# A change to a kernel

A Trainium2 kernel in raw Bass. Each change is traced through the code before it is run; then its result is given, and at the end why.

## The inputs

The reference program's inputs, by name, type and shape:

~~~text
x: float32 [32, 32, 256]
ctx_1024: float32 [32, 257, 256]
L0_xattn_Wq: float32 [256, 256]
L0_xattn_bq: float32 [256]
L0_xattn_Wk: float32 [256, 256]
L0_xattn_bk: float32 [256]
L0_xattn_Wv: float32 [256, 256]
L0_xattn_bv: float32 [256]
L0_xattn_Wo: float32 [256, 256]
L0_xattn_bo: float32 [256]
L0_attn_qkv_w: float32 [256, 768]
L0_attn_qkv_b: float32 [768]
L0_attn_rq_w: float32 [256, 64]
L0_attn_rq_b: float32 [64]
L0_attn_rkv_w: float32 [256, 128]
L0_attn_rkv_b: float32 [128]
L0_attn_rout_w: float32 [64, 256]
L0_attn_rout_b: float32 [256]
L0_attn_out_w: float32 [256, 256]
L0_attn_out_b: float32 [256]
L0_attn_gl_w: float32 [16, 1]
L0_attn_gr_w: float32 [16, 1]
L0_ffn_ln1_w: float32 [256]
L0_ffn_ln1_b: float32 [256]
L0_ffn_w_qkv: float32 [256, 768]
L0_ffn_w_proj: float32 [256, 256]
L0_ffn_ln2_w: float32 [256]
L0_ffn_ln2_b: float32 [256]
L0_ffn_gate_w: float32 [256, 8]
L0_ffn_gate_b: float32 [8]
L0_ffn_w1: float32 [8, 256, 1024]
L0_ffn_w2: float32 [8, 1024, 256]
L1_xattn_Wq: float32 [256, 256]
L1_xattn_bq: float32 [256]
L1_xattn_Wk: float32 [256, 256]
L1_xattn_bk: float32 [256]
L1_xattn_Wv: float32 [256, 256]
L1_xattn_bv: float32 [256]
L1_xattn_Wo: float32 [256, 256]
L1_xattn_bo: float32 [256]
L1_attn_Wq: float32 [256, 1024]
L1_attn_Wkv: float32 [256, 2048]
L1_attn_Wo: float32 [1024, 256]
L1_attn_bo: float32 [256]
L1_attn_rel_emb: float32 [32, 16]
L1_ffn_ln1_weight: float32 [256]
L1_ffn_ln1_bias: float32 [256]
L1_ffn_ln2_weight: float32 [256]
L1_ffn_ln2_bias: float32 [256]
L1_ffn_qkv_weight: float32 [384, 256]
L1_ffn_proj_weight: float32 [256, 256]
L1_ffn_router_weight: float32 [16, 256]
L1_ffn_moe_w1: float32 [16, 512, 256]
L1_ffn_moe_w2: float32 [16, 256, 512]
~~~

## The kernel

This version passes the check below. Parts that the changes do not touch are left out, as marked.

~~~python
import concourse.bass as bass
from concourse import mybir
from contextlib import ExitStack
F32 = mybir.dt.float32
U32 = mybir.dt.uint32
I32 = mybir.dt.int32
ALU = mybir.AluOpType
ACT = mybir.ActivationFunctionType
AX = mybir.AxisListType
P = 128
D = 256
DK = D // P
SEQS, SEQ = 32, 32
TOK = SEQS * SEQ
TILES = TOK // P
SPT = P // SEQ
CTX = 257
HEADS = 16
HD = D // HEADS
HPG = 4
GROUPS = HEADS // HPG
# ... lines 22 to 33 left out
ROWS = {n: (i * D, D) for names in (("L0x_bo", "L0a_bo", "L0f_ln2_w", "L0f_ln2_b", "L0f_gate_b"),
                                    ("L1x_bo", "L1a_bo", "L1f_ln2_w", "L1f_ln2_b")) for i, n in enumerate(names)}
# ... lines 36 to 41 left out
for _name, _n in (("ident", P), ("qmask", HPG), ("scaled_qmask", HPG), ("vmask", HPG), ("fold", SEQ), ("own_batch", SEQS * 8),
                  ("group_mask", GROUPS), ("same_head", P), ("not_first", P), ("row_not_first", 1),
                  ("mask_L0a", SEQ), ("mask_L1f", SEQ), ("before", P), ("ones", P), ("countdown", 16),
# ... lines 45 to 49 left out
    def __init__(self, eng, sem, n=0):
        self.eng, self.sem, self.n = eng, sem, n
# ... lines 52 to 55 left out
def kernel_program(nc, io, out):
    ctx = ExitStack()
    with ctx:
        def sb(name, shape, dt=F32):
            return ctx.enter_context(nc.sbuf_tensor(name, shape, dt))
# ... lines 61 to 69 left out
        xw = sb("xw", [P, 4, DK, D])
# ... lines 71 to 89 left out
        def carve(region, sizes):
            at, got = 0, []
            for n in sizes:
                got.append(region[:, at:at + n])
                at += n
            return got
        zeros = sb("zeros", [P, D])
        zeros_set = sem("zeros_set")
        zeroed = sem("zeroed")
# ... lines 99 to 105 left out
        def shared_signals():
            started = {}
            def signal(name, total):
                if name not in shared:
                    shared[name] = [sem(name), 0]
                handle, count = shared[name]
                started[id(handle)] = count
# ... lines 113 to 119 stand in the diff
                + [DK * HPG * SEQ] * 2 + [D] * 2 + [32] * 2 + [P] * 2 + [DK * SEQS, DK * P, 4 * D])
            ctxT = [t.rearrange("p (k n) -> p k n", k=DK) for t in (ctx_a, ctx_b)]
            kT = [t.rearrange("p (k n) -> p k n", k=DK) for t in (kt_a, kt_b)]
            v = [t.rearrange("p (c n) -> p c n", c=2) for t in (v_a, v_b)]
            probs = [t.rearrange("p (g n) -> p g n", g=GROUPS) for t in (p_a, p_b)]
            probsT = [t.rearrange("p (c g n) -> p c g n", c=2, g=GROUPS) for t in (pt_a, pt_b)]
# ... lines 126 to 133 left out
            wq, wk, wv, wo = (xw[:, i] for i in range(4))
            signal, since = shared_signals()
            w_loaded = signal("xattn_w_loaded", 16 * len(weights))
# ... lines 137 to 169 left out
            x_done = signal("xattn_x_done", TILES // 2)
# ... lines 171 to 178 left out
            def steps(eng, step):
                step(0, 0, first=True)
                step(1, 1)
                with eng.Fori(1, SEQS // 2 - 1) as i:
                    step(2 * i, 0)
# ... lines 184 to 193 stand in the diff
                        eng.wait_ge(v_done, since(v_done) + b - 1)
                    eng.dma_start(ctxT[par], io["ctxT"][bass.ds(b, 1)].rearrange("o p k n -> p (o k) n")) \
                       .then_inc(ctx_loaded[par], 16)
                load(0, 0, after=False)
                load(1, 1, after=False)
# ... lines 199 to 201 left out
            def pool(eng):
# ... lines 203 to 206 left out
                for k in range(DK):
                    eng.tensor_copy(last_rep[:, k], last_ctx[:, k].unsqueeze(2).broadcast_to([P, SEQS, GROUPS])) \
# ... lines 209 to 213 left out
                def build_qbd(b, par, after=True):
                    if after:
                        eng.wait_ge(scores_done, since(scores_done) + 4 * b - 4)
                    eng.tensor_tensor(
                        qbd[par],
                        qT[:, :, bass.ds(b * SEQ, SEQ)].unsqueeze(2).broadcast_to([P, DK, HPG, SEQ]),
                        const("qmask").unsqueeze(1).unsqueeze(3).broadcast_to([P, DK, HPG, SEQ]),
                        ALU.mult).then_inc(qbd_ready, 1)
                eng.wait_ge(qT_ready, since(qT_ready) + 4)
                build_qbd(0, 0, after=False)
                def step(b, par, first=False, last=False):
                    if not last:
                        build_qbd(b + 1, 1 - par, after=not first)
# ... lines 227 to 229 left out
                    eng.tensor_tensor(
                        zlast[par].rearrange("p (i g) -> p i g", g=GROUPS),
                        probs[par][:, :, CTX - 1:CTX].rearrange("p g o -> p o g").broadcast_to([P, 8, GROUPS]),
                        const("own_batch")[:, bass.ds(8 * b, 8)].unsqueeze(2).broadcast_to([P, 8, GROUPS]),
                        ALU.mult).then_inc(z_ready, 1)
                steps(eng, step)
            def pe(eng):
# ... lines 237 to 244 left out
                eng.wait_ge(w_loaded, since(w_loaded) + 64)
# ... lines 246 to 292 left out
                def step(b, par, first=False, last=False):
# ... lines 294 to 297 left out
                    if not last:
# ... lines 299 to 303 left out
                    if not last:
# ... lines 305 to 343 left out
            def act(eng):
# ... lines 345 to 360 left out
                def out_feats(b, par, first=False):
                    eng.wait_ge(collapse_done, since(collapse_done) + b + 1)
                    for m in range(DK):
                        t = eng.activation(featT[:, m, bass.ds(b * SEQ, SEQ)], bank_oT[:, m], ACT.Identity,
                                           bias=col(f"{L}_bv", m))
                    t.then_inc(oT_ready, 1)
                def step(b, par, first=False, last=False):
# ... lines 368 to 377 left out
                    if not last:
# ... lines 379 to 383 left out
            def dve(eng):
                chain = Chain(eng, chain_sem, since(chain_sem))
                x_before(eng)
# ... lines 387 to 405 left out
                eng.tensor_tensor(vlast[0:32].rearrange("p (s g n) -> p s g n", s=4, g=GROUPS),
                                  bank[0:32, 0:2, :].rearrange("p a (b g n) -> p (a b) g n", b=2, g=GROUPS),
                                  const("group_mask")[0:32].unsqueeze(1).unsqueeze(3)
                                  .broadcast_to([32, 4, GROUPS, D // GROUPS]),
                                  ALU.mult).then_inc(vlast_ready, 1)
                def build_obd(b, par):
# ... lines 412 to 415 left out
                    for g in range(GROUPS):
                        t = eng.scalar_tensor_tensor(
# ... lines 418 to 420 left out
                            const("vmask").unsqueeze(2).broadcast_to([P, HPG, HD]), ALU.mult, ALU.mult)
                    t.then_inc(obd_ready, 1)
                def step(b, par, first=False, last=False):
# ... lines 424 to 435 left out
                    for c in range(2):
# ... lines 437 to 439 left out
                        eng.tensor_copy(probsT[par][:, c], bank_pT[c]).then_inc(pT_ready, 1)
# ... lines 441 to 446 left out
                for i in range(TILES // 2):
                    eng.wait_ge(proj_done, since(proj_done) + i + 1)
                    pair = x[:, 2 * i:2 * i + 2].rearrange("p c n -> p (c n)")
                    eng.tensor_tensor(pair, bank[:, i, :], pair, ALU.add).then_inc(x_done, 1)
# ... lines 451 to 457 stand in the diff
            var_ready = signal("norm_var_ready", 1)
            rstd_ready = signal("norm_rstd_ready", 1)
            done = signal("norm_done", TILES)
            def pool(eng):
                eng.wait_ge(constants_set, 1)
                eng.wait_ge(var_ready, since(var_ready) + 1)
                eng.tensor_tensor(rstd[:], vareps[:], minus_half[:], ALU.pow).then_inc(rstd_ready, 1)
            def dve(eng):
                chain = Chain(eng, chain_sem, since(chain_sem))
                before(eng)
                for c in range(TILES):
                    t = eng.bn_stats(stats[:, c], src[:, c])
                chain.link(t)
                for c in range(TILES):
                    t = eng.bn_aggr(moments[:, c], stats[:, c])
                chain.link(t)
                eng.tensor_scalar(vareps[:], moments[:, :, 1], EPS, None, ALU.add).then_inc(var_ready, 1)
                eng.wait_ge(rstd_ready, since(rstd_ready) + 1)
# ... lines 476 to 483 stand in the diff
            NG = GROUPS + (1 if latent else 0)
            LINKS = 5 if latent else 4
            NB = NG * SPT
            (hN, hT, hT4, kT, qbd, vbd, probs, probsT, oT) = carve(
# ... lines 488 to 510 left out
            w_loaded = sem(f"{L}_w_loaded")
# ... lines 512 to 533 left out
            x_done = signal("attn_x_done", TILES)
# ... lines 535 to 558 left out
            def steps(eng, step):
# ... lines 560 to 563 left out
                step(TILES - 1, last=True)
            def sp(eng):
                load_after(eng)
# ... lines 567 to 577 stand in the diff
                    eng.wait_ge(w_loaded, 16 * len(weights))
                    for k in range(DK):
                        for i in range(2):
                            eng.tensor_copy(
                                w_qkv[:, k, (i + 1) * D:(i + 2) * D].rearrange("p (g r d) -> p g r d", g=GROUPS, r=HPG),
# ... lines 583 to 588 stand in the diff
                if latent:
                    setup_ready(eng, L)
                    for w, v in ((gate_l, "L0a_gl"), (gate_r, "L0a_gr")):
                        eng.tensor_tensor(w, const("same_head"), col(v).broadcast_to([P, P]), ALU.mult) \
                           .then_inc(gate_w_ready, 1)
                stage_in(1)
                with eng.Fori(2, TILES) as c:
                    stage_in(c)
            def pe(eng):
                def transposes(c, first=False):
                    eng.wait_ge(hN_ready, since(hN_ready) + c + 1)
# ... lines 600 to 660 left out
                def weigh(c, first=False):
# ... lines 662 to 665 left out
                    for g in range(GROUPS):
                        r = (g % 2) * LAT
                        for j in range(SPT):
                            at = block_at(g, j) * SEQ
                            t = eng.matmul(bank_oT[r:r + LAT, g // 2, j * SEQ:(j + 1) * SEQ], vbd[:, j, g],
                                           probsT[:, at:at + SEQ], start=True, stop=True)
                    if latent:
                        for j in range(SPT):
                            at = block_at(GROUPS, j) * SEQ
                            t = eng.matmul(bank_lat[:, j * SEQ:(j + 1) * SEQ], r_vbd[:, j],
                                           probsT[:, at:at + SEQ], start=True, stop=True)
                    t.then_inc(pv_done, 1)
                def remote(c, first=False):
                    eng.wait_ge(oT_ready, since(oT_ready) + c + 1)
                    if not first:
                        eng.wait_ge(x_done, since(x_done) + c)
# ... lines 682 to 691 left out
                def output(c, first=False):
                    if latent:
                        eng.wait_ge(mixT_ready, c + 1)
                    else:
                        eng.wait_ge(oT_ready, since(oT_ready) + c + 1)
                        if not first:
                            eng.wait_ge(x_done, since(x_done) + c)
# ... lines 699 to 701 left out
                def step(c, first=False, second=False, last=False):
# ... lines 703 to 705 left out
                    if not last:
# ... lines 707 to 717 left out
                eng.wait_ge(w_loaded, 16 * len(weights))
# ... lines 719 to 809 left out
            def dve(eng):
                def softmax(c, first=False):
# ... lines 812 to 837 left out
                    eng.transpose(probsT, probs).then_inc(pT_ready, 1)
# ... lines 839 to 873 left out
                def add_output(c):
                    eng.wait_ge(out_done, since(out_done) + c + 1)
                    to = dst[:, bass.ds(c, 1)].rearrange("p o n -> p (o n)")
                    eng.tensor_tensor(to, bank_out, to, ALU.add).then_inc(x_done, 1)
# ... lines 878 to 896 left out
            def x_after(eng):
                eng.wait_ge(x_done, since(x_done) + TILES)
            return dict(sp=sp, pool=pool, pe=pe, act=act, dve=dve), x_after
        def experts_top1(L, tok, normed, wb, gate_w, gate_b, before):
            scr_in, scr_out = io["scratch_in0"], io["scratch_out0"]
            E, HID, NBLK = 8, 1024, TILES + 8 - 1
# ... lines 903 to 908 left out
            def small(name, shape, dt=F32):
                return sb(f"{L}_{name}", [P] + shape, dt)
# ... lines 911 to 921 left out
            owner = small("owner", [NBLK], I32)
# ... lines 923 to 943 left out
            x_done = sem(f"{L}_x_done")
# ... lines 945 to 948 left out
            def steps(eng, step):
# ... lines 950 to 952 left out
                step(NBLK - 1, last=True)
            def sp(eng):
                eng.dma_start(gw[:], gate_w).then_inc(gate_loaded, 16)
                def load(b, wait=True):
                    if wait:
                        eng.wait_ge(inT_done, b)
                    eng.dma_start(block_in, scr_in[bass.ds(b * P, P), :]).then_inc(in_loaded, 16)
# ... lines 960 to 963 left out
            def pool(eng):
                eng.wait_ge(zeroed, 32)
                for c in range(TILES):
                    eng.wait_ge(slot_ready, 1)
                    eng.indirect_dma_start(scr_in, bass.IndirectOffsetOnAxis(ap=slot[:, c:c + 1], axis=0),
                                           normed[:, c], None, bounds_check=NBLK * P - 1,
                                           oob_is_err=False).then_inc(scattered, 16)
                def keep(b):
                    eng.wait_ge(out_ready, b + 1)
                    eng.dma_start(scr_out[bass.ds(b * P, P), :], block_out).then_inc(out_kept, 16)
# ... lines 974 to 977 left out
                for c in range(TILES):
                    eng.indirect_dma_start(back[:, c], None, scr_out,
                                           bass.IndirectOffsetOnAxis(ap=slot[:, c:c + 1], axis=0),
                                           bounds_check=NBLK * P - 1, oob_is_err=False).then_inc(gathered[c // 4], 16)
            gathered = [sem(f"{L}_gathered{i}") for i in range(2)]
            def pe(eng):
# ... lines 984 to 999 left out
                eng.matmul(bank[:, 5, 0:TILES * E], const("before"), flat, start=True, stop=False,
# ... lines 1001 to 1007 left out
                def transpose_in(b, first=False):
                    eng.wait_ge(in_loaded, 16 * b + 16)
# ... lines 1010 to 1020 stand in the diff
                                           big[:, bass.ds(e * (DK * HID) + k * HID + i * 512, 512)],
                                           start=k == 0, stop=k == DK - 1)
                    t.then_inc(up_done, 1)
                def transpose_hidden(b, first=False):
                    eng.wait_ge(hid_ready, b + 1)
                    if not first:
                        eng.wait_ge(hidT_ready, b)
# ... lines 1028 to 1053 stand in the diff
                    eng.wait_ge(sT_done, i + 1)
                    eng.activation(hT[:, :, 2 * i * P:(2 * i + 2) * P].rearrange("p k (c n) -> p c k n", c=2),
                                   bank[:, i, :].rearrange("p (c k n) -> p c k n", c=2, k=DK),
# ... lines 1057 to 1068 left out
            def dve(eng):
                chain = Chain(eng, chain_sem)
                before(eng)
                chain.link(eng.tensor_tensor(normed, normed, w_norm.unsqueeze(1).broadcast_to([P, TILES, D]),
                                             ALU.mult))
                eng.tensor_tensor(normed, normed, b_norm.unsqueeze(1).broadcast_to([P, TILES, D]), ALU.add) \
# ... lines 1075 to 1077 left out
                chain.link(eng.tensor_tensor(logits[:], bank[:, 4, 0:TILES * E].rearrange("p (c e) -> p c e", e=E),
                                             gate_b.unsqueeze(1).broadcast_to([P, TILES, E]), ALU.add))
                chain.link(eng.tensor_reduce(best[:], logits[:], AX.X, ALU.max))
                chain.link(eng.tensor_tensor(onehot[:], logits[:], best[:].unsqueeze(2).broadcast_to([P, TILES, E]),
                                             ALU.is_equal))
                chain.link(eng.tensor_tensor(logits[:], onehot[:], const("countdown")[:, 8:16].unsqueeze(1)
                                             .broadcast_to([P, TILES, E]), ALU.mult))
                chain.link(eng.tensor_reduce(best[:], logits[:], AX.X, ALU.max))
                eng.tensor_tensor(onehot[:], logits[:], best[:].unsqueeze(2).broadcast_to([P, TILES, E]),
# ... lines 1087 to 1091 left out
                chain.link(eng.tensor_tensor(grid, count[:].unsqueeze(2).broadcast_to([P, E, TILES]),
                                             const("multiples").unsqueeze(1).broadcast_to([P, E, TILES]),
# ... lines 1094 to 1096 left out
                chain.link(eng.tensor_tensor(upto, n_blocks[:].unsqueeze(1).broadcast_to([P, E, E]),
# ... lines 1098 to 1100 left out
                chain.link(eng.tensor_tensor(ended, block_end[:].unsqueeze(1).broadcast_to([P, NBLK, E]),
                                             const("iota")[:, 0:NBLK].unsqueeze(2).broadcast_to([P, NBLK, E]),
                                             ALU.is_le))
                chain.link(eng.tensor_reduce(owner_f[:], ended, AX.X, ALU.add))
                eng.tensor_scalar(owner[:], owner_f[:], float(E - 1), None, ALU.min).then_inc(owner_ready, 1)
                chain.link(eng.tensor_tensor(block_end[:], block_end[:], n_blocks[:], ALU.subtract))
                chain.link(eng.tensor_scalar(block_end[:], block_end[:], float(P), None, ALU.mult))
                chain.link(eng.tensor_tensor(logits[:], bank[:, 5, 0:TILES * E].rearrange("p (c e) -> p c e", e=E),
                                             block_end[:].unsqueeze(1).broadcast_to([P, TILES, E]), ALU.add))
# ... lines 1110 to 1129 left out
                def step(b, first=False, last=False):
                    if not last:
# ... lines 1132 to 1136 left out
                for c in range(TILES):
                    if c % 4 == 0:
                        eng.wait_ge(gathered[c // 4], 16 * 4)
                    eng.tensor_tensor(x[:, c], x[:, c], back[:, c], ALU.add).then_inc(x_done, 1)
            def x_after(eng):
                eng.wait_ge(x_done, TILES)
            return dict(sp=sp, pool=pool, pe=pe, act=act, dve=dve), x_after
        def wide_attention(L, src, emb, before, load_after, banks_free):
# ... lines 1145 to 1151 left out
            probsT, rel_bias = carve(big[:, 28672:], [HEADS * P, HEADS * SEQ])
            probsT = probsT.rearrange("p (a n) -> p a n", a=HEADS)
# ... lines 1154 to 1160 left out
            w_loaded = sem(f"{L}_w_loaded")
            bias_added = sem(f"{L}_bias_added")
            blocks_cleared = sem(f"{L}_blocks_cleared")
# ... lines 1164 to 1179 left out
            x_done = sem(f"{L}_x_done")
# ... lines 1181 to 1186 left out
            def steps(eng, step):
# ... lines 1188 to 1190 left out
                step(TILES - 1, last=True)
            def sp(eng):
                load_after(eng)
                for dram, tile in ((w_rows("L1_attn_Wq"), wq), (w_rows("L1_attn_Wkv"), wkv),
                                   (io["L1_attn_Wo"].rearrange("(k p) n -> p k n", p=P), wo),
# ... lines 1196 to 1209 stand in the diff
                    stage_in(c)
            def pe(eng):
                eng.wait_ge(w_loaded, 80)
# ... lines 1213 to 1250 left out
                def weigh(c, first=False):
# ... lines 1252 to 1255 left out
                    for h in range(HEADS):
                        r = (h % 2) * WHD
                        t = eng.matmul(bank_oT[r:r + WHD, h // 2], v_w[:, h * WHD:(h + 1) * WHD],
                                       probsT[:, (h % 2) * 8 + h // 2], start=True, stop=True)
                    t.then_inc(pv_done, 1)
                def output(c, first=False):
                    eng.wait_ge(oT_ready, c + 1)
                    if not first:
                        eng.wait_ge(x_done, c)
# ... lines 1265 to 1288 left out
            def act(eng):
# ... lines 1290 to 1315 left out
                def step(c, first=False, last=False):
                    if not last:
# ... lines 1318 to 1320 left out
                    if not last:
# ... lines 1322 to 1326 left out
            def dve(eng):
                before(eng)
# ... lines 1329 to 1334 left out
                def softmax(c, first=False):
# ... lines 1336 to 1348 left out
                    eng.tensor_tensor(s3, s3, row_max[:].unsqueeze(2).broadcast_to([P, HEADS, SEQ]), ALU.subtract) \
# ... lines 1350 to 1353 left out
                    link(eng.tensor_tensor(s3, s3, inv_sum[:].unsqueeze(2).broadcast_to([P, HEADS, SEQ]), ALU.mult))
                    if first:
                        eng.wait_ge(blocks_cleared, 1)
                    else:
                        eng.wait_ge(pv_done, c)
                    for j in range(SPT):
                        own = slice(j * SEQ, (j + 1) * SEQ)
                        t = eng.transpose(probsT[own, :, own], s3[own])
                    t.then_inc(pT_ready, 1)
                def add_output(c):
                    eng.wait_ge(out_done, c + 1)
                    to = x[:, bass.ds(c, 1)].rearrange("p o n -> p (o n)")
                    eng.tensor_tensor(to, bank_out, to, ALU.add).then_inc(x_done, 1)
                def step(c, first=False, last=False):
                    if not first:
                        add_output(c - 1)
                    if not last:
                        softmax(c + 1)
                softmax(0, first=True)
# ... lines 1373 to 1380 stand in the diff
            E, HID, CAP, HALF = 16, 512, 160, 80
            ROWS_E = E * CAP
            KH = HID // P
# ... lines 1384 to 1390 left out
            back = [back1.rearrange("p (c n) -> p c n", c=TILES),
                    xw[:].rearrange("p i k n -> p (i k) n")]
            w_norm, b_norm = wb
            def small(name, shape, dt=F32):
                return sb(f"{L}_{name}", [P] + shape, dt)
# ... lines 1396 to 1407 left out
            w_loaded = sem(f"{L}_w_loaded")
# ... lines 1409 to 1430 left out
            x_done = sem(f"{L}_x_done")
# ... lines 1432 to 1434 left out
            def expert_rows(dram, e):
                return dram[bass.ds(e * CAP, CAP), :].rearrange("(i p) n -> p i n", p=HALF)
            def steps(eng, step):
# ... lines 1438 to 1440 left out
                step(E - 1, last=True)
            def sp_weights(eng):
                load_after(eng)
                eng.dma_start(gw[:], router).then_inc(gate_loaded, 16)
                for i, (name, k) in enumerate((("L1_ffn_w1T", DK), ("L1_ffn_w2T", KH))):
                    for e in range(0, E, 2):
                        at = i * 16384 + e * 1024
                        eng.dma_start(big[:, at:at + 2048].rearrange("p (e k n) -> p e k n", e=2, k=k),
                                      io[name][e:e + 2].rearrange("e (k p) n -> p e k n", p=P)).then_inc(w_loaded, 16)
            def sp(eng):
# ... lines 1451 to 1458 left out
            def pool(eng):
                eng.wait_ge(zeroed, 32)
                for i in range(2):
                    eng.wait_ge(slot_ready, i + 1)
                    for c in range(TILES):
                        eng.indirect_dma_start(scr_in, bass.IndirectOffsetOnAxis(ap=slot_to[i][:, c:c + 1], axis=0),
# ... lines 1465 to 1473 left out
                for c in range(TILES):
                    for i in range(2):
                        eng.indirect_dma_start(back[i][:, c], None, scr_out,
                                               bass.IndirectOffsetOnAxis(ap=slot_from[i][:, c:c + 1], axis=0),
                                               bounds_check=ROWS_E - 1,
                                               oob_is_err=False).then_inc(gathered[c // 4], 16)
            def pe(eng):
# ... lines 1481 to 1512 left out
                def up(e, first=False):
                    eng.wait_ge(inT_ready, e + 1)
                    eng.wait_ge(w_up_ready, e + 1)
                    for i in range(2):
                        if not first:
                            eng.wait_ge(hid_ready, 2 * e + i - 1)
                        for m in range(2):
                            at = (2 * i + m) * P
                            for k in range(DK):
                                t = eng.matmul(bank_up[i][:, m], w_up3[:, k, at:at + P], rows_inT[:, k],
                                               start=k == 0, stop=k == DK - 1)
                        t.then_inc(up_done, 1)
                def down(e, first=False):
                    if not first:
                        eng.wait_ge(out_ready, e)
                    for i in range(2):
                        for k in range(KH):
                            if i == 0 and k % 2 == 0:
                                eng.wait_ge(hid_ready, 2 * e + 1 + k // 2)
                            t = eng.matmul(bank_down[:, i], hidT[:, k, i * HALF:(i + 1) * HALF],
                                           big[:, bass.ds(e * (KH * D) + 16384 + k * D, D)],
                                           start=k == 0, stop=k == KH - 1)
                    t.then_inc(down_done, 1)
                def step(e, first=False, last=False):
                    if not last:
                        transpose_in(e + 1)
                    down(e, first=first)
                    if not last:
                        up(e + 1)
                eng.wait_ge(w_loaded, 16 * E)
                transpose_in(0, first=True)
                up(0, first=True)
# ... lines 1545 to 1563 left out
            def dve(eng):
                chain = Chain(eng, chain_sem)
                before(eng)
                setup_ready(eng, L)
                chain.link(eng.tensor_tensor(normed, normed, w_norm.unsqueeze(1).broadcast_to([P, TILES, D]),
                                             ALU.mult))
                eng.tensor_tensor(normed, normed, b_norm.unsqueeze(1).broadcast_to([P, TILES, D]), ALU.add) \
                   .then_inc(scaled_ready, 2)
                chain.link(eng.tensor_tensor(x[:], x[:], tok, ALU.add))
                def over_experts(v):
                    return v.unsqueeze(2).broadcast_to([P, TILES, E])
                def over_tiles(v):
                    return v.unsqueeze(1).broadcast_to([P, TILES, E])
# ... lines 1577 to 1609 left out
                def features_in(e, first=False):
                    if not first:
                        eng.wait_ge(up_done, 2 * e)
                    eng.tensor_copy(w_up, big[:, bass.ds(e * (DK * HID), DK * HID)]).then_inc(w_up_ready, 1)
# ... lines 1614 to 1620 left out
                def step(e, first=False, last=False):
                    if not last:
                        features_in(e + 1)
                    rows_back(e, first=first)
                eng.wait_ge(w_loaded, 16 * E)
                features_in(0, first=True)
                steps(eng, step)
                for c in range(TILES):
# ... lines 1629 to 1633 left out
                    eng.scalar_tensor_tensor(x[:, c], back[1][:, c], top[1][:, c:c + 1], x[:, c], ALU.mult,
                                             ALU.add).then_inc(x_done, 1)
            w_up3 = w_up.rearrange("p (k n) -> p k n", k=DK)
            def x_after(eng):
                eng.wait_ge(x_done, TILES)
            return dict(sp=sp, sp_weights=sp_weights, pool=pool, pe=pe, act=act, dve=dve), x_after
        def x_start(eng):
            eng.wait_ge(x_loaded, 16)
        layers = []
        def add(made):
            layers.append(made[0])
            return made[1]
        def w_rows(name):
# ... lines 1647 to 1653 stand in the diff
        after_L0a = add(self_attention(
            "L0a", tokA, x,
            [(w_rows("L0_attn_qkv_w"), w_qkv), (w_rows("L0_attn_out_w"), w_out), (w_rows("L0_attn_rq_w"), rq_w),
             (w_rows("L0_attn_rkv_w"), rkv_w), (io["L0_attn_rout_w"], rout_w[0:LAT])],
            w_qkv, w_out, after, mask="mask_L0a", latent=(rq_w, rkv_w, rout_w, gate_l), out_bias=row("L0a_bo")))
        experts_loaded = sem("experts_loaded")
        def load_experts(eng):
            after_L0x(eng)
            for e in range(8):
                eng.dma_start(big[:, e * 2048:(e + 1) * 2048].rearrange("p (k n) -> p k n", k=DK),
                              io["L0_ffn_w1"][e].rearrange("(k p) n -> p k n", p=P)).then_inc(experts_loaded, 16)
            for e in range(8):
# ... lines 1666 to 1668 left out
                eng.dma_start(big[:, at:at + 2048].rearrange("p (k n) -> p k n", k=8),
                              io["L0_ffn_w2"][e].rearrange("(k p) n -> p k n", p=P)).then_inc(experts_loaded, 16)
        xw_flat = xw[:].rearrange("p i k n -> p (i k n)")
        f_qkv, f_out = (t.rearrange("p (k n) -> p k n", k=DK) for t in carve(xw_flat, [DK * 3 * D, DK * D]))
        after = add(norm_tokens("L0f_norm1", x, tokA, after_L0a))
        after = add(norm_tokens("L0f_norm2", tokA, tokB, after))
        L0f = self_attention(
            "L0f", tokB, tokA, [(w_rows("L0_ffn_w_qkv"), f_qkv), (w_rows("L0_ffn_w_proj"), f_out)],
            f_qkv, f_out, after, ln=("L0f_ln1_w", "L0f_ln1_b"), bias=False, load_after=after_L0x)
        layers.append(dict(sp=L0f[0].pop("sp")))
# ... lines 1679 to 1685 stand in the diff
        def load_rows(eng):
            after_L0m(eng)
# ... lines 1688 to 1703 stand in the diff
        def after_turn(eng):
            eng.wait_ge(x_turned, 16 * SPT)
        layers.append(dict(sp=turn_x))
        after = add(norm_tokens("L1f_norm1", x, tokA, after_turn))
        after = add(norm_tokens("L1f_norm2", tokA, tokB, after))
        L1f, after = self_attention(
# ... lines 1710 to 1716 stand in the diff
                                  w_rows("L1_ffn_router_weightT"), after, after_L1a)
        layers.insert(len(layers) - 4, dict(sp=L1m.pop("sp_weights")))
        layers.append(L1m)
        block = ctx.enter_context(nc.Block())
        @block.sync
        def _(sync):
            sync.dma_start(x[:], io["x"].rearrange("(c p) d -> p c d", p=P)).then_inc(x_loaded, 16)
            sync.dma_start(consts[:], io["consts"]).then_inc(setup_loaded, 16)
            sync.dma_start(cols[:], io["cols"]).then_inc(setup_loaded, 16)
            sync.dma_start(rows[:], io["rows0"].broadcast_to([P, NROWS])).then_inc(setup_loaded, 16)
            for layer in layers:
                if "sp" in layer:
                    layer["sp"](sync)
            after(sync)
            turned = out.rearrange("(i c j) n -> j i c n", j=SPT, c=TILES)
            for j in range(SPT):
                sync.dma_start(turned[j], x[j * SEQ:(j + 1) * SEQ]).then_inc(out_stored, 16)
            sync.wait_ge(out_stored, 16 * SPT)
        @block.gpsimd
# ... lines 1736 to 1746 stand in the diff
        @block.tensor
        def _(pe):
            for layer in layers:
# ... lines 1750 to 1752 left out
        def _(act):
            for layer in layers:
# ... lines 1755 to 1757 left out
        def _(dve):
            for layer in layers:
                if "dve" in layer:
                    layer["dve"](dve)
def _shape_constants():
    import numpy as np
    p = np.arange(P)
    first, second = p % SEQ, p // SEQ
    earlier = first[:, None] < first[None]
    table = {
# ... lines 1768 to 1779 left out
        "before": p[:, None] < p[None],
# ... lines 1781 to 1801 left out
def kernel(**inputs):
# ... lines 1803 to 1840 left out
    for n in ("Wq", "Wk", "Wv", "Wo"):
        arrays["L0_xattn_" + n] = a["L0_xattn_" + n]
# ... lines 1843 to 1847 left out
    for n in ("Wq", "Wk", "Wv", "Wo"):
        arrays["L1_xattn_" + n] = a["L1_xattn_" + n].T
    for n in ("Wq", "Wkv", "Wo", "rel_emb"):
# ... lines 1851 to 1857 left out
    io = {k: nc.dram_tensor("in_" + k, v.shape, mybir.dt.from_np(v.dtype), kind="ExternalInput").ap()
          for k, v in arrays.items()}
    out = nc.dram_tensor("out", (TOK, D), F32, kind="ExternalOutput").ap()
    for name, n in (("scratch_in0", 15 * P), ("scratch_out0", 15 * P), ("scratch_in1", 20 * P),
                    ("scratch_out1", 20 * P), ("scratch_x", TOK)):
        io[name] = nc.dram_tensor(name, (n, D), F32, kind="Internal").ap()
# ... lines 1864 to 1866 left out
~~~

## The check

Each version is built for the chip and then run in the instruction-level simulator with its race detector on. The run must end, and the outputs must be finite and agree with the reference within bounds. A version can fail by a data race, a semaphore race, a deadlock, NaN or inf, wrong values, a read of memory that it has not written, or a refusal by the build. The simulator fills memory that was never written with NaN and refuses most reads of bytes that still belong to an earlier tile.

## Change 1, to the kernel above

~~~diff
--- before.py
+++ after.py
@@ -113,7 +113,7 @@
                 shared[name][1] += total
                 return handle
             return signal, lambda handle: started[id(handle)]
-        def cross_attention(L, weights, x_before):
+        def cross_attention(L, weights, x_before, weights_before):
             (ctx_a, ctx_b, kt_a, kt_b, v_a, v_b, p_a, p_b, pt_a, pt_b, qbd_a, qbd_b, o_a, o_b,
              z_a, z_b, zt_a, zt_b, last_ctx, last_rep, vlast) = carve(
                 big, [DK * CTX] * 2 + [DK * CTX] * 2 + [2 * D] * 2 + [GROUPS * CTX] * 2 + [2 * GROUPS * P] * 2
@@ -184,10 +184,12 @@
                     step(2 * i + 1, 1)
                 step(SEQS - 2, 0)
                 step(SEQS - 1, 1, last=True)
+            def sp_weights(eng):
+                weights_before(eng)
+                for i, w in enumerate(weights):
+                    eng.dma_start(xw[:, i], w.rearrange("(k p) n -> p k n", p=P)).then_inc(w_loaded, 16)
             def sp(eng):
                 x_before(eng)
-                for i, w in enumerate(weights):
-                    eng.dma_start(xw[:, i], w.rearrange("(k p) n -> p k n", p=P)).then_inc(w_loaded, 16)
                 eng.dma_start(last_ctx, io["ctx_lastT"].rearrange("(k p) s -> p k s", p=P)).then_inc(last_loaded, 16)
                 def load(b, par, after=True):
                     if after:
@@ -451,7 +453,7 @@
             featN = qT[:].rearrange("p k (c n) -> p (k c) n", n=D)
             def x_after(eng):
                 eng.wait_ge(x_done, since(x_done) + TILES // 2)
-            return dict(sp=sp, pool=pool, pe=pe, act=act, dve=dve), x_after
+            return dict(sp=sp, sp_weights=sp_weights, pool=pool, pe=pe, act=act, dve=dve), x_after
         def norm_tokens(L, src, dst, before, more=()):
             signal, since = shared_signals()
             chain_sem = signal("norm_chain", 2)
@@ -476,8 +478,8 @@
                 for c in range(TILES):
                     eng.tensor_scalar(dst[:, c], src[:, c], moments[:, c, 0:1], rstd[:, c:c + 1],
                                       ALU.subtract, ALU.mult).then_inc(done, 1)
-            def after(eng):
-                eng.wait_ge(done, since(done) + TILES)
+            def after(eng, tiles=TILES):
+                eng.wait_ge(done, since(done) + tiles)
             return dict(pool=pool, dve=dve), after
         def self_attention(L, src, dst, weights, w_qkv, w_out, before, mask=None, ln=None, bias=True,
                            latent=None, spread_kv=None, out_bias=None, load_after=lambda eng: None):
@@ -567,11 +569,11 @@
                 for dram, tile in weights:
                     eng.dma_start(tile, dram).then_inc(w_loaded, 16)
             def pool(eng):
-                before(eng)
                 def stage_in(c, wait=True):
                     if wait:
                         eng.wait_ge(nT_done, since(nT_done) + c)
                     eng.tensor_copy(hN, src[:, bass.ds(c, 1)].rearrange("p o n -> p (o n)")).then_inc(hN_ready, 1)
+                before(eng, 1)
                 stage_in(0, wait=False)
                 if spread_kv:
                     narrow, nq = spread_kv
@@ -583,6 +585,7 @@
                                 narrow[:, k, nq + i * LAT:nq + (i + 1) * LAT].rearrange("p (g d) -> p g d", g=GROUPS)
                                 .unsqueeze(2).broadcast_to([P, GROUPS, HPG, HD])).then_inc(kv_spread, 1)
                         eng.tensor_copy(w_qkv[:, k, 0:D], narrow[:, k, 0:nq]).then_inc(kv_spread, 1)
+                before(eng)
                 if out_bias is not None:
                     for c in range(TILES):
                         eng.tensor_tensor(dst[:, c], dst[:, c], out_bias, ALU.add).then_inc(bias_added, 1)
@@ -1010,11 +1013,12 @@
                     for k in range(DK):
                         t = eng.transpose(bank_inT[:, k], block_in[:, k * P:(k + 1) * P], ident)
                     t.then_inc(inT_done, 1)
-                def up(b, first=False):
+                def expert(b):
+                    return eng.value_load(owner[0:1, bass.ds(b, 1)], min_val=0, max_val=E - 1)
+                def up(b, e, first=False):
                     eng.wait_ge(inT_ready, b + 1)
                     if not first:
                         eng.wait_ge(hid_ready, b)
-                    e = eng.value_load(owner[0:1, bass.ds(b, 1)], min_val=0, max_val=E - 1)
                     for i in range(2):
                         for k in range(DK):
                             t = eng.matmul(bank_up[i], block_inT[:, k],
@@ -1028,26 +1032,27 @@
                     for k in range(HID // P):
                         t = eng.transpose(bank_hT[k // 4][:, k % 4], hid[:, k * P:(k + 1) * P], ident)
                     t.then_inc(hidT_done, 1)
-                def down(b, first=False):
+                def down(b, e, first=False):
                     eng.wait_ge(hidT_ready, b + 1)
                     if not first:
                         eng.wait_ge(out_ready, b)
-                    e = eng.value_load(owner[0:1, bass.ds(b, 1)], min_val=0, max_val=E - 1)
                     for k in range(HID // P):
                         t = eng.matmul(bank_down, hidT[:, k], big[:, bass.ds(e * (HID // P * D) + 16384 + k * D, D)],
                                        start=k == 0, stop=k == HID // P - 1)
                     t.then_inc(down_done, 1)
                 def step(b, first=False, last=False):
-                    if not last:
+                    own = expert(b)
+                    if not last:
+                        following = expert(b + 1)
                         transpose_in(b + 1)
                     transpose_hidden(b, first=first)
                     if not last:
-                        up(b + 1)
-                    down(b, first=first)
+                        up(b + 1, following)
+                    down(b, own, first=first)
                 eng.wait_ge(owner_ready, 1)
                 eng.wait_ge(experts_loaded, 16 * 16)
                 transpose_in(0, first=True)
-                up(0, first=True)
+                up(0, expert(0), first=True)
                 steps(eng, step)
             def act(eng):
                 for i in range(TILES // 2):
@@ -1196,14 +1201,15 @@
                                    (io["buckets"].rearrange("b (k n) -> b k n", k=SEQ), buckets), (emb, emb_sb[:])):
                     eng.dma_start(tile, dram).then_inc(w_loaded, 16)
             def pool(eng):
-                before(eng)
-                eng.memset(probsT, 0.0).then_inc(blocks_cleared, 1)
                 def stage_in(c, wait=True):
                     if wait:
                         eng.wait_ge(nT_done, c)
                     eng.tensor_copy(hN, src[:, bass.ds(c, 1)].rearrange("p o n -> p (o n)")).then_inc(hN_ready, 1)
+                before(eng, 1)
                 stage_in(0, wait=False)
+                eng.memset(probsT, 0.0).then_inc(blocks_cleared, 1)
                 setup_ready(eng, L)
+                before(eng)
                 for c in range(TILES):
                     eng.tensor_tensor(x[:, c], x[:, c], row(f"{L}_bo"), ALU.add).then_inc(bias_added, 1)
                 with eng.Fori(1, TILES) as c:
@@ -1373,8 +1379,8 @@
                 eng.wait_ge(bias_added, TILES)
                 steps(eng, step)
                 add_output(TILES - 1)
-            def x_after(eng):
-                eng.wait_ge(x_done, TILES)
+            def x_after(eng, tiles=TILES):
+                eng.wait_ge(x_done, tiles)
             return dict(sp=sp, pool=pool, pe=pe, act=act, dve=dve), x_after
         def experts_top2(L, tok, normed, wb, router, before, load_after):
             scr_in, scr_out = io["scratch_in1"], io["scratch_out1"]
@@ -1647,7 +1653,16 @@
             return io[name].rearrange("(k p) n -> p k n", p=P)
         tokA = featT[:].rearrange("p k (c n) -> p (k c) n", n=D)
         tokB = qT[:].rearrange("p k (c n) -> p (k c) n", n=D)
-        after_L0x = add(cross_attention("L0x", [io["L0_xattn_" + w] for w in ("Wq", "Wk", "Wv", "Wo")], x_start))
+        L0x, after_L0x = cross_attention("L0x", [io["L0_xattn_" + w] for w in ("Wq", "Wk", "Wv", "Wo")], x_start,
+                                         lambda eng: None)
+        layers += [dict(sp=L0x.pop("sp_weights")), L0x]
+        def zero_scratch(eng):
+            eng.wait_ge(zeros_set, 1)
+            for name in ("scratch_in0", "scratch_in1"):
+                n = io[name].shape[0] // P
+                eng.dma_start(io[name].rearrange("(b p) n -> p b n", p=P),
+                              zeros[:].unsqueeze(1).broadcast_to([P, n, D])).then_inc(zeroed, 16)
+        layers.append(dict(pool=zero_scratch))
         after = add(norm_tokens("L0a_norm", x, tokA, after_L0x))
         w_qkv, w_out, rq_w, rkv_w, rout_w, gate_l = carve(saw, [DK * 3 * D, DK * D, DK * LAT, DK * 2 * LAT, D, P])
         w_qkv, w_out, rq_w, rkv_w = (t.rearrange("p (k n) -> p k n", k=DK) for t in (w_qkv, w_out, rq_w, rkv_w))
@@ -1679,7 +1694,9 @@
         early = len(layers)
         layers.append(dict(sp=load_experts))
         layers.append(L0f[0])
-        after = add(norm_tokens("L0f_norm3", tokA, tokB, L0f[1]))
+        after_L0f = L0f[1]
+        after = add(norm_tokens("L0f_norm3", tokA, tokB, after_L0f))
+        before_experts = len(layers)
         after = add(experts_top1("L0m", tokA, tokB, (row("L0f_ln2_w"), row("L0f_ln2_b")),
                                  w_rows("L0_ffn_gate_w"), row("L0f_gate_b"), after))
         after_L0m = after
@@ -1688,16 +1705,19 @@
             eng.dma_start(rows[:, 0:NROWS1], io["rows1"].broadcast_to([P, NROWS1])).then_inc(setup_loaded, 16)
         narrow, s_qkv, s_out = (t.rearrange("p (k n) -> p k n", k=DK) for t in
                                 carve(saw, [DK * 384, DK * 3 * D, DK * D]))
-        L1x, after_L1x = cross_attention("L1x", [io["L1_xattn_" + w] for w in ("Wq", "Wk", "Wv", "Wo")], after_L0m)
+        L1x, after_L1x = cross_attention("L1x", [io["L1_xattn_" + w] for w in ("Wq", "Wk", "Wv", "Wo")], after_L0m,
+                                         after_L0f)
         L1a_norm, after = norm_tokens("L1a_norm", x, tokA, after_L1x)
         L1a, after_L1a = wide_attention("L1a", tokA, io["L1_attn_rel_emb"], after, after_L0m, after_L1x)
-        layers += [dict(sp=load_rows), dict(sp=L1a.pop("sp")), L1x, L1a_norm, L1a]
+        layers.insert(before_experts, dict(sp=L1x.pop("sp_weights")))
+        layers += [dict(sp=load_rows), L1x, L1a_norm, L1a]
         x_kept = sem("x_kept")
         x_turned = sem("x_turned")
         def turn_x(eng):
-            after_L1a(eng)
-            eng.dma_start(io["scratch_x"].rearrange("(c p) n -> p c n", p=P), x[:]).then_inc(x_kept, 16)
-            eng.wait_ge(x_kept, 16)
+            for c in range(TILES):
+                after_L1a(eng, c + 1)
+                eng.dma_start(io["scratch_x"][c * P:(c + 1) * P], x[:, c]).then_inc(x_kept, 16)
+            eng.wait_ge(x_kept, 16 * TILES)
             turned = io["scratch_x"].rearrange("(i c j) n -> j i c n", j=SPT, c=TILES)
             for j in range(SPT):
                 eng.dma_start(x[j * SEQ:(j + 1) * SEQ], turned[j]).then_inc(x_turned, 16)
@@ -1710,7 +1730,7 @@
             "L1f", tokB, tokA, [(w_rows("L1_ffn_qkv_weightT"), narrow), (w_rows("L1_ffn_proj_weightT"), s_out)],
             s_qkv, s_out, after, mask="mask_L1f", ln=("L1f_ln1_w", "L1f_ln1_b"), bias=False,
             spread_kv=(narrow, D), load_after=after_L0a)
-        layers.insert(early, dict(sp=L1f.pop("sp")))
+        layers.insert(early + 1, dict(sp=L1f.pop("sp")))
         layers.append(L1f)
         after = add(norm_tokens("L1f_norm3", tokA, tokB, after))
         L1m, after = experts_top2("L1m", tokA, tokB, (row("L1f_ln2_w"), row("L1f_ln2_b")),
@@ -1736,11 +1756,6 @@
         def _(pool):
             pool.memset(minus_half[:], -0.5).then_inc(constants_set, 1)
             pool.memset(zeros[:], 0.0).then_inc(zeros_set, 1)
-            pool.wait_ge(zeros_set, 1)
-            for name in ("scratch_in0", "scratch_in1"):
-                n = io[name].shape[0] // P
-                pool.dma_start(io[name].rearrange("(b p) n -> p b n", p=P),
-                               zeros[:].unsqueeze(1).broadcast_to([P, n, D])).then_inc(zeroed, 16)
             for layer in layers:
                 if "pool" in layer:
                     layer["pool"](pool)
~~~

### Trace

1. The diff in order.
 - `cross_attention` gains `weights_before`. The `xw` loads leave `sp` for `sp_weights`, still on `w_loaded`.
 - The norm's `after` gains `tiles`, a threshold on `norm_done`.
 - Self-attention's `pool` waits `before(eng, 1)`, then `stage_in(0)` and the kv spread, then the full `before(eng)`.
 - `experts_top1` on PE: `value_load` of `owner` moves into `expert(b)`, taken at the top of `step`.
 - Wide attention's `pool`: same split wait, and the `probsT` memset follows `stage_in(0)`. Its `x_after` gains `tiles`.
 - Layer list: L0x weights first; `zero_scratch` becomes a Pool layer; L1x weights go before `experts_top1`; L1a's `sp` follows L1x; L1f's `sp` goes to `early + 1`.
 - `turn_x` stores tile by tile. The Pool preamble loses the zeroing.

2. L0x weights. `layers += [dict(sp=L0x.pop("sp_weights")), L0x]` issues four DMAs on SP with no wait. `xw` has no earlier user, and PE still has `eng.wait_ge(w_loaded, since(w_loaded) + 64)`: 4 × 16 = 64. `x_before` stays ahead of the other SP loads. Closed.

3. L1x weights: can they overwrite `xw` while it is read? `f_qkv, f_out` are carved from `xw_flat` and belong to L0f. The load waits on `after_L0f`, all 8 `attn_x_done` increments. Each comes from `add_output` after `out_done`, so every L0f matmul reading `xw` precedes it. `experts_top1` then runs beside the loads. Its carves (lines 903 to 908) are left out; no printed line of that layer names `xw`. The `xw` used as `back[1]` belongs to `experts_top2`, much later, after L1x. On printed lines nothing clashes.

4. Is `w_loaded` ambiguous, being shared by L0x and L1x? L0x waits for 64, L1x for 64 + 64 = 128. L1x's increments start only after `after_L0f`, which lies behind L0x's work and hence behind PE's wait for 64. Every wait is for a full sum, as the Trainium skill's page on DMA asks. No wait can be met by the other group.

5. Partial norm wait. `tensor_scalar(dst[:, c], ...)` increments `done` once per tile, in `c` order on DVE. For L0f_norm2, with `since` = 16, Pool waits for 17 and reads tile 0 alone, while DVE writes tiles 1 to 7: disjoint bytes. An earlier norm cannot supply the seventeenth count. `stage_in(1)` comes after the full wait for 24, as do all `Fori` trips.

6. Does starting early expose other memory? For L0a, `dst` is `x`, which the norm reads. Pool's write `dst[:, c] + out_bias` sits after `before(eng)`, so the last norm read is over. `add_output` is on DVE, behind the norm and behind DVE's own full `before(eng)`, and the matching `attn_x_done` counts follow. The spread writes `s_qkv` in `saw`; it waits `w_loaded`, and those loads wait `after_L0a`, the end of the earlier `saw` weights' use. PE and ACT starting on tile 0 find the previous attention finished, since the norm itself begins behind its `before`. Closed.

7. Wide attention. `before(eng, 1)` implies L1a_norm began, which implies L1x's `x_done` is complete; `hN` and `probsT` are then as free as under the full wait. The memset still ends in `blocks_cleared`, and DVE waits `eng.wait_ge(blocks_cleared, 1)` before the transposes into `probsT`. The bias add into `x` follows the full `before(eng)`, so it cannot race the norm's reads. `hN_ready` for tile 0 precedes the memset without any dependence back. No cycle.

8. `value_load`. PE waits `owner_ready` before `up(0, expert(0), ...)`. DVE writes `owner` once, with the increment on that instruction. With NBLK = 15: step 0 takes owners 0 and 1; step 7 takes 7 and 8; step 13 takes 13 and 14; step 14 is `last`, takes 14 only, and never touches `following`. `up(b + 1, following)` and `down(b, own)` index the same experts as before. Two values are live at once instead of one after the other; registers are allocated for the author, and two is few.

9. List indices. `early` is where `load_experts` stands; L1f's `sp` now lands behind it. The insertion at `before_experts` was made first and lies further on, so neither is displaced wrongly. `len(layers) - 4` counts norm1, norm2, L1f and norm3, so `sp_weights` of L1m falls after `turn_x`. It then waits `after_L1a(eng)` with the default 8.

10. A consequence: formerly SP waited `after_L0a` (in L1f's `sp`) before `load_experts`; now `load_experts` starts behind `after_L0x` and can fill `big` from column 0 to 30719 during L0a. Does L0a use those columns? The region given to `carve(` is left out. L0f uses the same function while the same loads are in flight or finished, so its common buffers must lie elsewhere; the latent extras of L0a are not printed. The loader's first guard is `after_L0x`, a layer whose buffers are carved from `big`. No printed line puts L0a there.

11. SP order for hangs. `load_experts` waits L0x, L1f's `sp` waits L0a, L1x's weights wait L0f. L0f's weights were queued earlier, so L0f can finish. L1a's `sp` now comes behind L1x's `sp`, whose waits depend only on L1x and L0m. PE's wait for 80 comes after L1x's PE work. Later loading is no less ordered.

12. `zero_scratch`. It keeps `eng.wait_ge(zeros_set, 1)` after the memset, and two DMAs give 32. Both expert layers wait `zeroed, 32` on Pool before scattering, and the layer is appended ahead of them.

13. `turn_x`. For c = 0, 3, 7 SP waits `x_done` for 1, 4, 8; `add_output(c)` gives these in order on DVE, having added tile c last. Rows `c * P` to `c * P + 127` receive `x[:, c]`, matching the old `(c p)` layout. `x_kept` reaches 8 × 16 = 128 and is awaited in full before `x` is overwritten and `scratch_x` read. Closed.

14. Weighing: the riskiest new access is `load_experts` filling `big` beside L0a, with the `xw` load beside `experts_top1` next. `after_L0x(eng)` and `weights_before(eng)` order the printed users, though some carves are unseen. All else is closed by counts. The forecast is a pass.

Verdict before the run: it passes the check (chance of passing: 80 in 100).

### Result

The version passed the check.

## Why change 1 passed

A near version failed with a data race:

~~~text
RaceCondition: Single-core race (core 0)
WRITE(x) without proper synchronization with prior op READ(x) which is DVE instruction #437, but this WRITE is only synchronized with DVE instructions through #436.
Prior Instruction I-5024 : DVE TensorScalarPtr out=[dt.float32@featT_set+256:[[2048, 128], [1, 256]]] in=[dt.float32@x_set+256:[[2048, 128], [1, 256]], dt.float32@moments_set+2:[[16, 128], [1, 1]], dt.float32@rstd_set+1:[[8, 128], [1, 1]]] op0=AluOpType.subtract reverse0=False op1=AluOpType.mult reverse1=False apply_transpose=False is_tensor_scalar_addr=False is_scalar_tensor_tensor=False is_tensor_tensor_scan=False negate_second_output=False  update:S[norm_done]++1
[cut]
~~~

From that version to this one (the hunks that bear on the fault; 4 others are left out):

~~~diff
--- before.py
+++ after.py
@@ -586,4 +586,5 @@
                                 .unsqueeze(2).broadcast_to([P, GROUPS, HPG, HD])).then_inc(kv_spread, 1)
                         eng.tensor_copy(w_qkv[:, k, 0:D], narrow[:, k, 0:nq]).then_inc(kv_spread, 1)
+                before(eng)
                 if out_bias is not None:
                     for c in range(TILES):
@@ -594,5 +595,4 @@
                         eng.tensor_tensor(w, const("same_head"), col(v).broadcast_to([P, P]), ALU.mult) \
                            .then_inc(gate_w_ready, 1)
-                before(eng)
                 stage_in(1)
                 with eng.Fori(2, TILES) as c:
~~~

The easiest place to break is the early start of Pool in `self_attention`. `before(eng, 1)` lets `stage_in(0)` begin when only tile 0 is normalised. DVE may still be reading later tiles of `src` in `eng.tensor_scalar(dst[:, c], src[:, c], ...)`. For L0a the norm's source and the attention's `dst` are both `x`, and Pool rewrites `x` with `dst[:, c], dst[:, c], out_bias`. The full `before(eng)` directly ahead of `if out_bias is not None:` makes Pool wait for all 8 `norm_done` counts, so every one of those reads is over.

The near version has that wait only after the bias loop, ahead of `stage_in(1)`. Its message shows the result. The unordered read has `x_set+256`, `moments_set+2` and `rstd_set+1`, which is tile 1; the write is ordered with DVE only through #436, one instruction short of #437. The writer's entry is cut; it is likely Pool's bias add on tile 1. The deciding rule comes from the code and the message: a wait for one count covers one tile.

In wide attention, too, the passing version adds the bias to `x` behind a full `before(eng)`.

The trace in hindsight. Step 6 decided the case: it saw that L0a's `dst` is `x`, which the norm reads, and that the bias add stands behind the full wait, which is what the near run tests. Step 5's counts (17 for tile 0, 24 for all, with `since` = 16) agree with the code. The pass settles, in the simulator only, the doubts resting on left-out lines: the carves in step 3 and L0a's region in step 10. In step 8, "registers are allocated for the author" was a guess; the build went through. Neither new overlap was run on a chip.

To carry over. When a full wait is split so that one consumer can start on the first tile, check that each later write to the producer's source buffer still stands behind the full count, or at least behind the count that covers the tile it writes, above all an in-place add where source and destination are one tensor.
